# A change to a kernel

A Trainium2 kernel in Tile for eight cores. Each change is traced through the code before it is run; then its result is given, and at the end why.

## The reference

~~~python
import numpy as np
import jax
import jax.numpy as jnp
def _softmax(x, axis=-1):
    return jax.nn.softmax(x, axis=axis)
def _gelu(x):
    return jax.nn.gelu(x, approximate=True)
def _silu(x):
    return jax.nn.silu(x)
def _sigmoid(x):
    return jax.nn.sigmoid(x)
def _layernorm(x, axis=-1, eps=1e-05):
    m = jnp.mean(x, axis=axis, keepdims=True)
    v = jnp.var(x, axis=axis, keepdims=True)
    return (x - m) / jnp.sqrt(v + eps)
def _scatter_add(tgt, idx, src, axis=0):
    return tgt.at[idx].add(src)
def _segment_sum(src, seg, n):
    return jax.ops.segment_sum(src, seg, n)
kernel_name = 'mk_adj_seq_d1_adj_r2_ac45ef'
def setup_float32(seed: int=0):
    np.random.seed(seed)
    _w = jnp.asarray
    def _rec_inputs():
        import jax
        import jax.numpy as jnp
        _gk = jax.random.key(0)
        x = -0.0005207 + 1.001 * jax.random.normal(jax.random.fold_in(_gk, 1), (8, 2048, 128), jnp.float32)
        _w = (1.0 + jnp.arange(2048, dtype=jnp.float32)) ** (-0.5)
        _w = _w / _w.mean()
        _pij = jnp.clip(0.000976562 * _w[:, None] * _w[None, :], 0.0, 1.0)
        _a = jax.random.uniform(jax.random.fold_in(_gk, 2), (8, 2048, 2048)) < _pij
        _a = jnp.logical_or(_a, jnp.eye(2048, dtype=bool))
        _af = _a.astype(jnp.float32)
        _af = _af * jax.random.uniform(jax.random.fold_in(_gk, 3), (8, 2048, 2048), jnp.float32, 0.05, 1)
        adj = _af
        return (x, adj)
    x, adj = _rec_inputs()
    def _L0_gnn_setup():
        import jax, jax.numpy as jnp
        import numpy as np
        ALPHA = 0.2
        key = jax.random.key(0)
        ks = jax.random.split(key, 6)
        B, N, F_IN, F_OUT = (4, 2048, 128, 128)
        return {'input': jax.random.normal(ks[0], (B, N, F_IN), dtype=jnp.float32), 'adj': jax.random.uniform(ks[1], (B, N, N), dtype=jnp.float32), 'W': jax.random.normal(ks[2], (F_IN, F_OUT), dtype=jnp.float32) * (np.sqrt(2.0) / np.sqrt(F_IN)), 'a1': jax.random.normal(ks[3], (F_OUT, 1), dtype=jnp.float32) * 0.1, 'a2': jax.random.normal(ks[4], (F_OUT, 1), dtype=jnp.float32) * 0.1, 'bias': jax.random.normal(ks[5], (N, F_OUT), dtype=jnp.float32) * 0.02}
    _L0_gnn_all = _L0_gnn_setup()
    _L0_gnn_in = {k: v for k, v in _L0_gnn_all.items() if k in ('W', 'a1', 'a2', 'bias')}
    del _L0_gnn_all
    return {'x': x, 'adj': adj, 'L0_gnn_W': _L0_gnn_in['W'], 'L0_gnn_a1': _L0_gnn_in['a1'], 'L0_gnn_a2': _L0_gnn_in['a2'], 'L0_gnn_bias': _L0_gnn_in['bias']}
def reference_float32(x, adj, L0_gnn_W, L0_gnn_a1, L0_gnn_a2, L0_gnn_bias):
    import jax
    import jax.numpy as jnp
    def _L0_gnn_ref(input, adj, W, a1, a2, bias):
        import jax, jax.numpy as jnp
        import numpy as np
        ALPHA = 0.2
        h = jnp.einsum('bnf,fo->bno', input, W)
        f1 = h @ a1
        f2 = h @ a2
        e = f1 + jnp.swapaxes(f2, 1, 2)
        e = jnp.where(e >= 0, e, ALPHA * e)
        attention = jax.nn.softmax(adj * e, axis=1)
        h_prime = jnp.einsum('bij,bjo->bio', attention, h) + bias[None, :, :]
        return h_prime + input
    x = _L0_gnn_ref(x, adj, L0_gnn_W, L0_gnn_a1, L0_gnn_a2, L0_gnn_bias)
    return x
_drawn_inputs = setup_float32
def setup_float32(seed=0):
    import zlib
    import numpy as np
    out = dict(_drawn_inputs(seed))
    spreads = {}
    factors = {'L0_gnn_a1': 3.197, 'L0_gnn_a2': 2.793, 'L0_gnn_bias': 2.837}
    for name, (base, spread) in spreads.items():
        noise = np.random.default_rng([zlib.crc32(name.encode()), seed]).standard_normal(out[name].shape)
        drawn = base * np.exp(spread * noise) if base else spread * noise
        out[name] = jnp.asarray(drawn.astype(out[name].dtype))
    for name, factor in factors.items():
        out[name] = (out[name] * factor).astype(out[name].dtype)
    return out
def setup_inputs():
    return {k: jnp.asarray(v).astype(jnp.bfloat16) for k, v in setup_float32(0).items()}
def reference(**inputs):
    out = reference_float32(**{k: v.astype(jnp.float32) for k, v in inputs.items()})
    return jax.tree.map(lambda v: v.astype(jnp.bfloat16), out)
~~~

## The kernel

This version passes the check below.

~~~python
from contextlib import ExitStack
from concourse import mybir, bass
from concourse.masks import make_identity
from concourse.replica_groups import get_cc_xor_peer_info
B, N, F = 8, 2048, 128
P = 128
NT = N // P
NC, CW = 4, 512
BF = mybir.dt.bfloat16
FH = mybir.dt.float16
F32 = mybir.dt.float32
ACT = mybir.ActivationFunctionType
ALU = mybir.AluOpType
AX = mybir.AxisListType
ET = mybir.EngineType
KIND = "RRRRTTTTTTTTTTTT"
ADD = "DMPDMMMPPPDMPDPP"
XHAT = "AAAAAAAADDADDDDD"
ORDER = ("u0 u1 u2 t1 p0 u4 u6 u8 p1 u5 p2 t3 u3 r0 r1 p3 u7 p4 r2 u14 r3 p5 u9 r4 p6 "
         "u11 p7 r5 p8 r6 u12 u10 p9 r7 p10 r8 u15 p11 p12 r9 u13 r10 p13 p14 r11 r12 r13 p15 r14 r15")
POOL = "m1 a2 m4 a2 m5 a8 m6 a8 a7 a7 a9 m11 a9 a12 a14 a12 a15 a14 a15"
GATE = [-1, -1, -1, 0, 1, 3, 3, 4, 5, 7, 8, 8, 8, 8]
BIAS_AFTER = 8
UBUFS = 7
Z_LO, Z_HI, F_MAX = 1e-25, 1e25, 200.0
def input_shard_spec():
    return {
        "x": (("core_a", "core_b", "hbm"), None, None),
        "adj": (("core_a", "core_b", "hbm"), None, None),
    }
def safe_y(nc, epool, wpool, spool, yps, ops, adj_sb, KIND, col, block, xT, xj, wsp, f2, ident, take_y):
    H = N // 2
    f1 = [epool.tile([P, H], F32, name=f"f1f{h}", tag="u") for h in range(2)]
    for c in range(4):
        ps = yps.tile([P, 512], F32, name="f1g", tag=f"y{c}")
        for h in range(2):
            nc.tensor.matmul(ps[:], lhsT=wsp[:, 0, h:h + 1].to_broadcast([P, P]), rhs=xT[:, 512 * c:512 * c + 512],
                             start=(h == 0), stop=(h == 1))
        nc.vector.tensor_copy(out=f1[c // 2][:, 512 * (c % 2):512 * (c % 2) + 512], in_=ps[:])
    y = [yps.tile([P, 512], F32, name=f"yf{c}", tag=f"y{c}") for c in range(4)]
    for jt in range(NT):
        j = col[jt]
        m = spool.tile([P, 4], F32, name="m")
        z = spool.tile([P, 4], F32, name="zf")
        s, Pt = [], wpool.tile([P, N], BF, name="Pf", tag="Pt", bufs=4)
        for h in range(2):
            e = epool.tile([P, H], F32, name="ef", tag="u")
            nc.vector.tensor_scalar(out=e[:], in0=f1[h][:], scalar1=f2[:, j:j + 1], scalar2=None, op0=ALU.add)
            nc.vector.scalar_tensor_tensor(out=e[:], in0=e[:], scalar=0.2, in1=e[:], op0=ALU.mult, op1=ALU.max)
            if KIND[jt] == "T":
                a = adj_sb[jt][:, H * h:H * h + H]
            else:
                ps = ops.tile([P, H], BF, name="aTf", tag="o3")
                for t in range(8):
                    nc.tensor.transpose(ps[:, t * P:(t + 1) * P], block(jt, 8 * h + t), ident[:])
                a = ps[:]
            nc.vector.tensor_tensor(out=e[:], in0=a, in1=e[:], op=ALU.mult)
            nc.vector.tensor_reduce(out=m[:, h:h + 1], in_=e[:], axis=AX.X, op=ALU.max)
            s.append(e)
        nc.vector.tensor_tensor(out=m[:, 2:3], in0=m[:, 0:1], in1=m[:, 1:2], op=ALU.max)
        nc.vector.tensor_scalar(out=m[:, 3:4], in0=m[:, 2:3], scalar1=-1.0, scalar2=None, op0=ALU.mult)
        for h in range(2):
            nc.scalar.activation(out=Pt[:, H * h:H * h + H], in_=s[h][:], func=ACT.Exp, bias=m[:, 3:4], accum_out=z[:, h:h + 1])
        nc.vector.tensor_tensor(out=z[:, 2:3], in0=z[:, 0:1], in1=z[:, 1:2], op=ALU.add)
        nc.vector.reciprocal(out=z[:, 3:4], in_=z[:, 2:3])
        xh = spool.tile([P, F], BF, name="xf", tag="xh")
        nc.vector.tensor_scalar(out=xh[:], in0=xj[:, j, :], scalar1=z[:, 3:4], scalar2=None, op0=ALU.mult)
        for c in range(4):
            nc.tensor.matmul(y[c][:], lhsT=xh[:], rhs=Pt[:, 512 * c:512 * c + 512], start=(jt == 0), stop=(jt == NT - 1))
    for c in range(4):
        take_y(c, y)
def kernel(tc, ins, outs):
    nc = tc.nc
    x, adj = ins["x"], ins["adj"]
    W, a1, a2, bias = ins["L0_gnn_W"], ins["L0_gnn_a1"], ins["L0_gnn_a2"], ins["L0_gnn_bias"]
    out = outs[0]
    with ExitStack() as stack:
        cpool = stack.enter_context(tc.sbuf_pool(name="const", bufs=1))
        epool = stack.enter_context(tc.sbuf_pool(name="ework", bufs=UBUFS))
        wpool = stack.enter_context(tc.sbuf_pool(name="work", bufs=3))
        spool = stack.enter_context(tc.sbuf_pool(name="small", bufs=4))
        yps = stack.enter_context(tc.psum_pool(name="yps", bufs=1))
        psum = stack.enter_context(ExitStack())
        aps = psum.enter_context(tc.psum_pool(name="aps", bufs=2))
        xT = cpool.tile([P, N], BF, name="xT")
        xj = cpool.tile([P, NT, F], BF, name="xj")
        Wsb = cpool.tile([P, F], BF, name="Wsb")
        a12 = cpool.tile([P, 2], BF, name="a12")
        bi = cpool.tile([P, NT, F], BF, name="bi")
        adj_v = adj[0].rearrange("(t p) j -> p t j", p=P)
        loads, col = [], {}
        for k in range(NT):
            last = next((l for l in reversed(loads) if l[0] == "R"), None)
            if KIND[k] == "R" and last is not None and len(last[1]) == 1:
                last[1].append(k)
                continue
            loads.append((KIND[k], [k], sum(1 if l[0] == "T" else 2 for l in loads)))
        adj_sb = {}
        for i, (kind, tiles, c0) in enumerate(loads):
            tl = cpool.tile([P, N * len(tiles)], BF, name=f"adj{i}")
            for h, k in enumerate(tiles):
                adj_sb[k], col[k] = tl, c0 + h
        def load(i):
            kind, tiles, c0 = loads[i]
            src = adj[0][:, P * c0:P * (c0 + len(tiles))]
            dst = adj_sb[tiles[0]]
            if kind == "T":
                return nc.sync.dma_start_transpose(out=dst[:], in_=src)
            return nc.sync.dma_start(out=dst[:].rearrange("p (t w) -> p t w", t=NT), in_=src.rearrange("(t p) j -> p t j", p=P))
        nc.sync.dma_start(out=Wsb[:], in_=W[:, :])
        nc.sync.dma_start_transpose(out=xT[:], in_=x[0])
        nc.scalar.dma_start(out=a12[:, 0:1], in_=a1[:, :])
        nc.gpsimd.dma_start(out=a12[:, 1:2], in_=a2[:, :])
        ident = cpool.tile([P, P], BF, name="ident")
        make_identity(nc, ident[:])
        f08 = cpool.tile([P, N], FH, name="f08")
        f02 = cpool.tile([P, N], FH, name="f02")
        f12 = cpool.tile([P, NT, 2], F32, name="f12")
        f2 = f12[:, :, 1]
        f2n = cpool.tile([P, NT], F32, name="f2n")
        wz = cpool.tile([P, 512], BF, name="wz")
        Z = cpool.tile([P, NT], F32, name="Z")
        wact = cpool.tile([P, 1], F32, name="wact")
        WT = cpool.tile([P, F], BF, name="WT")
        wsp = cpool.tile([P, 2, 2], BF, name="wsp")
        yT = cpool.tile([P, N], BF, name="yT")
        ones = cpool.tile([P, 1], BF, name="ones")
        flg = cpool.tile([1, 1], mybir.dt.int32, name="flg")
        every = cpool.tile([P, B, NT * F], BF, name="every")
        sync_on = lambda d, m: tc.add_manual_dep(
            d.ins, m.ins.name, mybir.DependencyInfo(mybir.DependencyClass.Sync, mybir.DependencyReason.DATA), reason="pace the loads")
        with tc.manual_schedule(engines={ET.PE, ET.DVE, ET.Activation, ET.Pool, ET.SP}):
            for i in range(len(loads)):
                if GATE[i] < 0:
                    load(i)
            nc.vector.memset(wz[:], 0.0)
            nc.scalar.activation(out=wact[:], in_=wz[:, 0:1], func=ACT.Exp)
            warm = aps.tile([P, 512], F32, name="warm", tag="aT")
            def warm_mm(n, w=512):
                for _ in range(n):
                    nc.tensor.matmul(warm[:, 0:w], lhsT=wz[:, 0:P], rhs=wz[:, 0:w], start=True, stop=True)
            warm_mm(4)
            wt_ps = yps.tile([P, F], BF, name="wt_ps", tag="y0")
            nc.tensor.transpose(wt_ps[:], Wsb[:], ident[:])
            warm_mm(2)
            nc.vector.tensor_copy(out=WT[:], in_=wt_ps[:])
            wa_ps = yps.tile([P, 2], F32, name="wa_ps", tag="y1")
            nc.tensor.matmul(wa_ps[:], lhsT=WT[:], rhs=a12[:], start=True, stop=True)
            warm_mm(4)
            nc.vector.tensor_copy(out=wsp[:, :, 0], in_=wa_ps[:])
            nc.vector.tensor_tensor(out=wsp[:, :, 1], in0=wa_ps[:], in1=wsp[:, :, 0], op=ALU.subtract)
            f2_ps = aps.tile([P, NT, 2, 2], F32, name="f2_ps", tag="aT")
            f1_ps = [yps.tile([P, 512], F32, name=f"f1_{c}", tag=f"y{(c + 2) % 4}") for c in range(4)]
            for c in range(4):
                for h in range(2):
                    nc.tensor.matmul(f1_ps[c][:], lhsT=wsp[:, 0, h:h + 1].to_broadcast([P, P]), rhs=xT[:, 512 * c:512 * c + 512],
                                     start=(h == 0), stop=(h == 1))
                if c == 1:
                    for jt in range(NT):
                        nc.tensor.matmul(f2_ps[:, jt], lhsT=xT[:, P * jt:P * jt + P], rhs=wsp[:], start=True, stop=True)
            def evac(eng, dst, c, scale):
                if eng is nc.vector:
                    eng.tensor_scalar(out=dst[:, 512 * c:512 * c + 512], in0=f1_ps[c][:], scalar1=scale, scalar2=None, op0=ALU.mult)
                else:
                    eng.activation(out=dst[:, 512 * c:512 * c + 512], in_=f1_ps[c][:], func=ACT.Copy, scale=scale)
            evac(nc.vector, f08, 0, 0.8)
            evac(nc.scalar, f08, 1, 0.8)
            nc.vector.tensor_reduce(out=f12[:], in_=f2_ps[:], axis=AX.X, op=ALU.add)
            nc.vector.tensor_scalar(out=f2n[:], in0=f2, scalar1=-0.8, scalar2=None, op0=ALU.mult)
            evac(nc.vector, f08, 2, 0.8)
            evac(nc.scalar, f08, 3, 0.8)
            for c in range(4):
                evac(nc.scalar, f02, c, 0.2)
            bad = cpool.tile([P, 3 * NT], BF, name="bad")
            lim = cpool.tile([P, 3 * NT], F32, name="lim")
            def flag(lo, hi, sl, src):
                nc.vector.tensor_scalar(out=lim[:, sl], in0=src, scalar1=hi, scalar2=lo, op0=ALU.min, op1=ALU.max)
                nc.vector.tensor_tensor(out=bad[:, sl], in0=lim[:, sl], in1=src, op=ALU.not_equal)
            nc.gpsimd.memset(ones[:], 1.0)
            flag(-F_MAX, F_MAX, slice(NT, 3 * NT), f12[:].rearrange("p t a -> p (t a)"))
            xj_ps = [yps.tile([P, 8, F], BF, name=f"xj_ps{h}", tag=f"y{h + 2}") for h in range(2)]
            def st_x():
                for h in range(2):
                    for jt in range(8):
                        o = P * (8 * h + jt)
                        nc.tensor.transpose(xj_ps[h][:, jt, :], xT[:, o:o + P], ident[:])
                    nc.scalar.copy(out=xj[:, 8 * h:8 * h + 8, :], in_=xj_ps[h][:])
            us, ss, aTs, Pts, xhs, halves = {}, {}, {}, {}, {}, {}
            def st_u(jt):
                c = col[jt]
                u = us[jt] = epool.tile([P, N], FH, name="u", tag="u")
                nc.vector.tensor_scalar(out=u[:], in0=f08[:], scalar1=f2n[:, c:c + 1], scalar2=f2[:, c:c + 1],
                                        op0=ALU.max, op1=ALU.add)
                if ADD[jt] == "D":
                    nc.vector.tensor_tensor(out=u[:], in0=u[:], in1=f02[:], op=ALU.add)
            def st_a(jt):
                h = halves[jt] = halves.get(jt, -1) + 1
                sl = slice(1024 * h, 1024 * h + 1024)
                nc.gpsimd.tensor_tensor(out=us[jt][:, sl], in0=us[jt][:, sl], in1=f02[:, sl], op=ALU.add)
            def st_dma(jt):
                nc.gpsimd.dma_start(out=us[jt][:], in_=f02[:], accum_op=ALU.add)
            def block(jt, t):
                _, tiles, c0 = next(l for l in loads if jt in l[1])
                o = P * (len(tiles) * t + col[jt] - c0)
                return adj_sb[jt][:, o:o + P]
            def st_t(jt):
                if KIND[jt] == "T":
                    aTs[jt] = adj_sb[jt][:]
                elif jt not in aTs:
                    aT = aps.tile([P, N], BF, name="aT", tag="aT")
                    for t in range(NT):
                        nc.tensor.transpose(aT[:, t * P:(t + 1) * P], block(jt, t), ident[:])
                    aTs[jt] = aT[:]
            def st_m(jt):
                s = ss[jt] = wpool.tile([P, N], FH, name="s")
                m = nc.vector.tensor_tensor(out=s[:], in0=aTs[jt], in1=us[jt][:], op=ALU.mult)
                for i, after in enumerate(GATE):
                    if after == jt:
                        sync_on(load(i), m)
                if jt == BIAS_AFTER:
                    d = nc.sync.dma_start(out=bi[:].rearrange("p (c k) f -> p c (k f)", c=4),
                                          in_=bias[:, :].rearrange("(c p k) f -> p c (k f)", c=4, k=4))
                    sync_on(d, m)
            def st_e(jt):
                Pt = Pts[jt] = wpool.tile([P, N], BF, name="Pt", tag="Pt", bufs=4)
                nc.scalar.activation(out=Pt[:], in_=ss[jt][:], func=ACT.Exp, accum_out=Z[:, jt:jt + 1])
            def st_r(jt):
                rz = spool.tile([P, 1], F32, name="rz")
                nc.vector.reciprocal(out=rz[:], in_=Z[:, jt:jt + 1])
                xh = xhs[jt] = spool.tile([P, F], BF, name="xh", tag="xh")
                if XHAT[jt] == "D":
                    nc.vector.tensor_scalar(out=xh[:], in0=xj[:, col[jt], :], scalar1=rz[:], scalar2=None, op0=ALU.mult)
                else:
                    nc.scalar.activation(out=xh[:], in_=xj[:, col[jt], :], func=ACT.Copy, scale=rz[:])
            y = []
            def st_y(jt):
                for c in range(4):
                    nc.tensor.matmul(y[c][:], lhsT=xhs[jt][:], rhs=Pts[jt][:, 512 * c:512 * c + 512],
                                     start=(jt == 0), stop=(jt == NT - 1))
            pool_order = POOL.split()
            cc = None
            for tok in ORDER.split():
                op, k = tok[0], int(tok[1:])
                if op == "r" and k == NT - 1:
                    break
                if op == "u":
                    st_u(k)
                elif op == "t":
                    st_t(k)
                elif op == "p":
                    st_t(k)
                    st_m(k)
                    st_e(k)
                    if k == 0:
                        st_x()
                        y += [yps.tile([P, 512], F32, name=f"y{c}", tag=f"y{c}") for c in range(4)]
                else:
                    st_r(k)
                    st_y(k)
                while pool_order and int(pool_order[0][1:]) in us:
                    pt = pool_order.pop(0)
                    (st_a if pt[0] == "a" else st_dma)(int(pt[1:]))
                if cc is None and not pool_order and tok == "p15":
                    cc = stack.enter_context(tc.collective(replica_groups=[list(range(8))], shared_outs=[every[:]], sems=13))
            psum.close()
            with tc.psum_pool(name="ops", bufs=1) as ops:
                o_ps = {}
                def start_rows(c):
                    o = o_ps[c] = ops.tile([P, 512], F32, name=f"o{c}", tag=f"o{c}")
                    nc.tensor.matmul(o[:], lhsT=ident[:], rhs=bi[:, 4 * c:4 * c + 4, :], start=True, stop=False, skip_group_check=True)
                    for k in range(4):
                        nc.tensor.matmul(o[:, k * P:(k + 1) * P], lhsT=xT[:, 512 * c + k:512 * c + 512:4], rhs=ident[:],
                                         start=False, stop=False, skip_group_check=True)
                def rows(c):
                    for k in range(4):
                        nc.tensor.matmul(o_ps[c][:, k * P:(k + 1) * P], lhsT=yT[:, 512 * c + k:512 * c + 512:4], rhs=Wsb[:],
                                         start=False, stop=(k == 3), skip_group_check=True)
                def copy(c, dst, src):
                    if c % 2 == 0:
                        nc.scalar.copy(out=dst, in_=src)
                    else:
                        nc.vector.tensor_copy(out=dst, in_=src)
                def take_y(c, y):
                    copy(c, yT[:, 512 * c:512 * c + 512], y[c][:])
                for c in range(3):
                    start_rows(c)
                st_r(NT - 1)
                flag(Z_LO, Z_HI, slice(0, NT), Z[:])
                st_y(NT - 1)
                fl = ops.tile([1, 3 * NT], F32, name="fl", tag="o3")
                nc.tensor.matmul(fl[:], lhsT=ones[:], rhs=bad[:], start=True, stop=True)
                take_y(0, y)
                take_y(1, y)
                with nc.allow_low_precision(reason="a count of at most 6144 is exact"):
                    nc.vector.tensor_reduce(out=flg[:], in_=fl[:], axis=AX.X, op=ALU.add)
                take_y(2, y)
                take_y(3, y)
                unsafe = nc.values_load(flg[0:1, 0:1], engines=[ET.PE, ET.DVE, ET.Activation], min_val=0, max_val=P * 3 * NT)
                with tc.If(unsafe > 0):
                    safe_y(nc, epool, wpool, spool, yps, ops, adj_sb, KIND, col, block, xT, xj, wsp, f2, ident, take_y)
                start_rows(3)
                for c in range(4):
                    rows(c)
                    copy(c, every[:, 0, 512 * c:512 * c + 512], o_ps[c][:])
        out_v = out.rearrange("b (c p k) f -> p c b (k f)", c=4, k=4)
        pieces = [((1,), 0, 4)] + [(w, c, c + 1) for w in ((4, 5), (2, 3), (6, 7)) for c in range(4)]
        for arm in tc.SwitchCoreId([ET.Pool, ET.SP], n=128):
            rank = arm.logical % 8
            info = {r: get_cc_xor_peer_info(arm.logical - rank + r, r) for r in range(1, 8)}
            if rank:
                to = info[rank]
                for c in range(NC):
                    sl = slice(CW * c, CW * c + CW)
                    sem = next(cc.sems[i] for i, (who, lo, hi) in enumerate(pieces) if rank in who and lo <= c < hi)
                    cc.remote_dma(every[:, rank, sl], every[:, 0, sl], remote_sem=sem,
                                  pid=to.peer_pid, routing_id=to.peer_routing_id, dma_engine_mask=to.peer_dma_mask)
            else:
                cc.wait_entry_barrier(synchronizes=[])
                def write(who, lo, hi):
                    for b in who:
                        nc.sync.dma_start(out=out_v[:, lo:hi, b, :],
                                          in_=every[:, b, CW * lo:CW * hi].rearrange("p (c w) -> p c w", c=hi - lo))
                write((0,), 0, 2)
                write((0,), 2, 4)
                for i, (who, lo, hi) in enumerate(pieces):
                    n = (hi - lo) * sum(bin(info[r].peer_dma_mask).count("1") for r in who)
                    cc.wait_inc(cc.sems[i], n, acquire=[every[:, who[0]:who[-1] + 1, CW * lo:CW * hi]])
                    write(who, lo, hi)
~~~

## The check

Each version is built for the chip and then run in the instruction-level simulator with its race detector on. The run must end, and the outputs must be finite and agree with the reference within bounds. A version can fail by a data race, a semaphore race, a deadlock, NaN or inf, wrong values, a read of memory that it has not written, or a refusal by the build. The simulator fills memory that was never written with NaN and refuses most reads of bytes that still belong to an earlier tile. Tile gives a tile its slot at its first write; tiles of one tag take their slots in the order in which the code first writes them, while other ready work may be reordered; a deadlock over slots is found when the kernel is built. The race detector takes semaphore waits and drains, with what follows from them, as order. Queue order serves between TensorE's matmuls and transposes, except in the row-tile case below; on another engine it does not order a compute instruction's write after an earlier compute instruction's read, whatever the distance. It also counts as data races, when nothing orders them, two engines on one PSUM bank and 32-partition quadrant, reads included; two matmuls from different row tiles of one tiling mode into one bank and quadrant; and two Pool instructions in which different Q7 cores both read or both write the same 16 partitions, the cores being counted from each operand's start partition. A wait on an engine's compute instruction covers its earlier compute instructions. Most reads of SBUF or PSUM bytes last written under another tensor's name are refused, padding included.

## Change 1, to the kernel above

~~~diff
--- before.py
+++ after.py
@@ -16,13 +16,13 @@
 KIND = "RRRRTTTTTTTTTTTT"
 ADD = "DMPDMMMPPPDMPDPP"
 XHAT = "AAAAAAAADDADDDDD"
-ORDER = ("u0 u1 u2 t1 p0 u4 u6 u8 p1 u5 p2 t3 u3 r0 r1 p3 u7 p4 r2 u14 r3 p5 u9 r4 p6 "
-         "u11 p7 r5 p8 r6 u12 u10 p9 r7 p10 r8 u15 p11 p12 r9 u13 r10 p13 p14 r11 r12 r13 p15 r14 r15")
+ORDER = ("u0 f0 u1 u2 d0 t1 p0 u4 u6 u8 p1 u5 p2 t3 u3 d3 r0 r1 p3 u7 p4 r2 u14 r3 p5 u9 r4 p6 "
+         "u11 p7 r5 p8 r6 u12 u10 d10 p9 r7 p10 r8 u15 p11 p12 r9 u13 d13 r10 p13 p14 r11 r12 r13 p15 r14 r15")
 POOL = "m1 a2 m4 a2 m5 a8 m6 a8 a7 a7 a9 m11 a9 a12 a14 a12 a15 a14 a15"
 GATE = [-1, -1, -1, 0, 1, 3, 3, 4, 5, 7, 8, 8, 8, 8]
 BIAS_AFTER = 8
 UBUFS = 7
-Z_LO, Z_HI, F_MAX = 1e-25, 1e25, 200.0
+Z_MAX, F_MAX = 1e25, 200.0
 def input_shard_spec():
     return {
         "x": (("core_a", "core_b", "hbm"), None, None),
@@ -119,12 +119,13 @@
         f2 = f12[:, :, 1]
         f2n = cpool.tile([P, NT], F32, name="f2n")
         wz = cpool.tile([P, 512], BF, name="wz")
-        Z = cpool.tile([P, NT], F32, name="Z")
+        zr = cpool.tile([P, NT + 1, 2], F32, name="zr")
+        zs = cpool.tile([P, 1], F32, name="zs")
         wact = cpool.tile([P, 1], F32, name="wact")
         WT = cpool.tile([P, F], BF, name="WT")
         wsp = cpool.tile([P, 2, 2], BF, name="wsp")
         yT = cpool.tile([P, N], BF, name="yT")
-        ones = cpool.tile([P, 1], BF, name="ones")
+        ones = cpool.tile([P, 1], F32, name="ones")
         flg = cpool.tile([1, 1], mybir.dt.int32, name="flg")
         every = cpool.tile([P, B, NT * F], BF, name="every")
         sync_on = lambda d, m: tc.add_manual_dep(
@@ -171,13 +172,13 @@
             evac(nc.scalar, f08, 3, 0.8)
             for c in range(4):
                 evac(nc.scalar, f02, c, 0.2)
-            bad = cpool.tile([P, 3 * NT], BF, name="bad")
-            lim = cpool.tile([P, 3 * NT], F32, name="lim")
-            def flag(lo, hi, sl, src):
-                nc.vector.tensor_scalar(out=lim[:, sl], in0=src, scalar1=hi, scalar2=lo, op0=ALU.min, op1=ALU.max)
-                nc.vector.tensor_tensor(out=bad[:, sl], in0=lim[:, sl], in1=src, op=ALU.not_equal)
             nc.gpsimd.memset(ones[:], 1.0)
-            flag(-F_MAX, F_MAX, slice(NT, 3 * NT), f12[:].rearrange("p t a -> p (t a)"))
+            nc.gpsimd.memset(zr[:, 0, :], 0.0)
+            far = cpool.tile([P, NT, 2], F32, name="far")
+            def st_flag():
+                nc.vector.tensor_tensor(out=far[:], in0=f12[:], in1=f12[:], op=ALU.mult)
+                nc.vector.tensor_scalar(out=far[:], in0=far[:], scalar1=F_MAX ** 2, scalar2=1e30, op0=ALU.is_gt, op1=ALU.mult)
+                nc.vector.tensor_reduce(out=zr[:, 0, 0:1], in_=far[:].rearrange("p t a -> p (t a)"), axis=AX.X, op=ALU.add)
             xj_ps = [yps.tile([P, 8, F], BF, name=f"xj_ps{h}", tag=f"y{h + 2}") for h in range(2)]
             def st_x():
                 for h in range(2):
@@ -191,12 +192,12 @@
                 u = us[jt] = epool.tile([P, N], FH, name="u", tag="u")
                 nc.vector.tensor_scalar(out=u[:], in0=f08[:], scalar1=f2n[:, c:c + 1], scalar2=f2[:, c:c + 1],
                                         op0=ALU.max, op1=ALU.add)
-                if ADD[jt] == "D":
-                    nc.vector.tensor_tensor(out=u[:], in0=u[:], in1=f02[:], op=ALU.add)
             def st_a(jt):
                 h = halves[jt] = halves.get(jt, -1) + 1
                 sl = slice(1024 * h, 1024 * h + 1024)
                 nc.gpsimd.tensor_tensor(out=us[jt][:, sl], in0=us[jt][:, sl], in1=f02[:, sl], op=ALU.add)
+            def st_d(jt):
+                nc.vector.tensor_tensor(out=us[jt][:], in0=us[jt][:], in1=f02[:], op=ALU.add)
             def st_dma(jt):
                 nc.gpsimd.dma_start(out=us[jt][:], in_=f02[:], accum_op=ALU.add)
             def block(jt, t):
@@ -223,15 +224,15 @@
                     sync_on(d, m)
             def st_e(jt):
                 Pt = Pts[jt] = wpool.tile([P, N], BF, name="Pt", tag="Pt", bufs=4)
-                nc.scalar.activation(out=Pt[:], in_=ss[jt][:], func=ACT.Exp, accum_out=Z[:, jt:jt + 1])
+                nc.scalar.activation(out=Pt[:], in_=ss[jt][:], func=ACT.Exp, accum_out=zr[:, 1 + jt, 0:1])
             def st_r(jt):
-                rz = spool.tile([P, 1], F32, name="rz")
-                nc.vector.reciprocal(out=rz[:], in_=Z[:, jt:jt + 1])
+                rz = zr[:, 1 + jt, 1:2]
+                nc.vector.reciprocal(out=rz, in_=zr[:, 1 + jt, 0:1])
                 xh = xhs[jt] = spool.tile([P, F], BF, name="xh", tag="xh")
                 if XHAT[jt] == "D":
-                    nc.vector.tensor_scalar(out=xh[:], in0=xj[:, col[jt], :], scalar1=rz[:], scalar2=None, op0=ALU.mult)
+                    nc.vector.tensor_scalar(out=xh[:], in0=xj[:, col[jt], :], scalar1=rz, scalar2=None, op0=ALU.mult)
                 else:
-                    nc.scalar.activation(out=xh[:], in_=xj[:, col[jt], :], func=ACT.Copy, scale=rz[:])
+                    nc.scalar.activation(out=xh[:], in_=xj[:, col[jt], :], func=ACT.Copy, scale=rz)
             y = []
             def st_y(jt):
                 for c in range(4):
@@ -245,6 +246,10 @@
                     break
                 if op == "u":
                     st_u(k)
+                elif op == "f":
+                    st_flag()
+                elif op == "d":
+                    st_d(k)
                 elif op == "t":
                     st_t(k)
                 elif op == "p":
@@ -284,22 +289,22 @@
                     copy(c, yT[:, 512 * c:512 * c + 512], y[c][:])
                 for c in range(3):
                     start_rows(c)
+                nc.vector.tensor_reduce(out=zs[:], in_=zr[:, 0:NT, :].rearrange("p t a -> p (t a)"), axis=AX.X, op=ALU.add)
+                fl = ops.tile([1, 1], F32, name="fl", tag="o3")
+                nc.tensor.matmul(fl[:], lhsT=ones[:], rhs=zs[:], start=True, stop=False)
                 st_r(NT - 1)
-                flag(Z_LO, Z_HI, slice(0, NT), Z[:])
+                for h in range(2):
+                    nc.tensor.matmul(fl[:], lhsT=ones[:], rhs=zr[:, NT, h:h + 1], start=False, stop=(h == 1))
+                nc.vector.tensor_scalar(out=flg[:], in0=fl[:], scalar1=Z_MAX, scalar2=None, op0=ALU.is_le)
                 st_y(NT - 1)
-                fl = ops.tile([1, 3 * NT], F32, name="fl", tag="o3")
-                nc.tensor.matmul(fl[:], lhsT=ones[:], rhs=bad[:], start=True, stop=True)
-                take_y(0, y)
-                take_y(1, y)
-                with nc.allow_low_precision(reason="a count of at most 6144 is exact"):
-                    nc.vector.tensor_reduce(out=flg[:], in_=fl[:], axis=AX.X, op=ALU.add)
-                take_y(2, y)
-                take_y(3, y)
-                unsafe = nc.values_load(flg[0:1, 0:1], engines=[ET.PE, ET.DVE, ET.Activation], min_val=0, max_val=P * 3 * NT)
-                with tc.If(unsafe > 0):
+                for c in range(4):
+                    take_y(c, y)
+                safe = nc.values_load(flg[0:1, 0:1], engines=[ET.PE, ET.DVE, ET.Activation], min_val=0, max_val=1)
+                with tc.If(safe < 1, preferred_fallthrough_block=False):
                     safe_y(nc, epool, wpool, spool, yps, ops, adj_sb, KIND, col, block, xT, xj, wsp, f2, ident, take_y)
-                start_rows(3)
                 for c in range(4):
+                    if c == 3:
+                        start_rows(3)
                     rows(c)
                     copy(c, every[:, 0, 512 * c:512 * c + 512], o_ps[c][:])
         out_v = out.rearrange("b (c p k) f -> p c b (k f)", c=4, k=4)
@@ -317,6 +322,10 @@
             else:
                 cc.wait_entry_barrier(synchronizes=[])
                 def write(who, lo, hi):
+                    if hi - lo == 1:
+                        nc.sync.dma_start(out=out_v[:, lo, who[0]:who[-1] + 1, :],
+                                          in_=every[:, who[0]:who[-1] + 1, CW * lo:CW * hi])
+                        return
                     for b in who:
                         nc.sync.dma_start(out=out_v[:, lo:hi, b, :],
                                           in_=every[:, b, CW * lo:CW * hi].rearrange("p (c w) -> p c w", c=hi - lo))
~~~

### Trace

1. Hunks in order:
 - `ORDER` gains `f0`, `d0`, `d3`, `d10`, `d13`. `Z_LO`/`Z_HI` become `Z_MAX`.
 - `Z` becomes `zr` [P,17,2] fp32, `zs` [P,1] is new, and `ones` turns fp32.
 - `flag`, `bad` and `lim` go. A Pool memset of `zr[:, 0, :]`, the tile `far` [P,16,2] and `st_flag` come.
 - The "D" add leaves `st_u` for `st_d`.
 - `st_e` accumulates into `zr[:, 1 + jt, 0:1]`, and `st_r` writes the reciprocal to `zr[:, 1 + jt, 1:2]` (tag `rz` gone).
 - The dispatch learns `f` and `d`.
 - The tail gets a three-matmul group in `fl` [1,1] (tag `o3`), an `is_le` into `flg`, an inverted `If`, and a later `start_rows(3)`.
 - One-chunk output pieces become one DMA for two batches.

2. Does every "D" tile still get its add, once and before use? `ADD = "DMPDMMMPPPDMPDPP"` has D at 0, 3, 10 and 13, and the four `d` tokens match. Order: `u0 … d0 t1 p0`; `u3 d3 … p3`; `u10 d10 p9 … p10`; `u13 d13 r10 p13`. Each lies between its `u` and its `p`. `POOL` names 1, 2, 4, 5, 6, 7, 8, 9, 11, 12, 14 and 15, none of them D, so no tile is added to twice.

3. Can the moved adds close a slot cycle in tag `u` (7 slots)? The order of `u` and `p` tokens is unchanged. At `u5` the tiles 0, 1, 2, 4, 6, 8 and 5 have been made, and 0 and 1 have already been consumed by `p0` and `p1`. At `u9`, after `p5`, the live ones are 6, 8, 7, 14 and 9. `st_d` needs only its own `u` and `f02`. The four `evac(nc.scalar, f02, c, 0.2)` calls stand before the loop on ScalarE and need only `f1_ps`. VectorE therefore never waits here on something queued behind itself.

4. Are all bytes of `zr` written before the wide read? `zs` reads `zr[:, 0:NT, :]`, entries 0 to 15. Entry 0 column 1 comes from `nc.gpsimd.memset(zr[:, 0, :], 0.0)`, and column 0 from that memset and then the `st_flag` reduce. Entries 1 to 15 hold jt = 0 to 14: column 0 from `st_e`, column 1 from `st_r`. The loop breaks only at `r15`, and `r14` precedes it, so every jt up to 14 has both. Entry 16 is read only by the later matmuls on `zr[:, NT, h:h + 1]`, after `p15` and `st_r(NT - 1)` in the code. No NaN bytes enter the sum.

5. Is the Pool memset ordered against VectorE's write of the same word? Both are accesses to one tile, `zr`, and Tile tracks write-after-write and generates the semaphore. `manual_schedule` fixes the engine order; the `sync_on` edges in it are additions for pacing, and the rest of the kernel has no hand-written waits. On Pool the neighbours are the `ones` memset and the `u` adds, on other bytes, all starting at partition 0, so a core meets only its own partitions.

6. `st_flag` runs three VectorE steps over `far`: square, compare-and-scale in place, reduce to [P,1]. Each reads what the previous one wrote; the Trainium skill warns that the DRAIN does not make a same-engine read-after-write safe, so a wait is needed. The tile is `far` throughout, so the dependency is visible to Tile. `far` has one producer chain and no second use, which excludes a late overwrite. In `st_r` the reciprocal and its use as pointer scalar have the same form, again through one tile; `rz` is a [P,1] slice, legal as `scale` and as `scalar1`, and fp32.

7. Is the `fl` group legal and sound? lhsT `ones` and rhs `zs` are both fp32 in SBUF, K = 128, M = 1, N = 1, output one fp32 in PSUM. The first has `start=True`, the next `start=False, stop=False`, the last `stop=True`. On PE, only these three touch the `o3` bank in that window: `start_rows` for c = 0 to 2 uses `o0` to `o2`, and `y` sits in the `yps` banks. No other `start` clears the group's bits. The Trainium skill states that clearing reaches only the bank written, so the open `y` groups keep theirs.

8. Bank conflicts at the tail: VectorE reads `fl` while PE runs `st_y(NT - 1)` in the y banks, which are different banks. `start_rows(3)` takes tag `o3` again and must wait for the release of `fl`, whose last reader is the `is_le`. `safe_y` takes `o3` for `aTf` between the two, inside the `If`. Could the one-slot tag lock? PE's later `o3` work needs VectorE's `is_le`, which itself needs three earlier PE matmuls, and VectorE's reads of each earlier `aTf`, which need earlier PE transposes: no cycle. PSUM counts four `yps` banks plus four `ops` banks, 8.

9. Numbers. f1 and f2 have a spread of about 5, far below 200, so entry 0 is 0. Most adjacency values are 0, giving exp(0) = 1, so Z is at least in the hundreds. The largest exponent is a few tens, so Z stays near 1e16 or below. Reciprocals are below 1. The total over 128 partitions stays below 1e25, `is_le` gives 1, and `safe < 1` is false. Taken by itself, the comparison is false for a NaN or inf, which is the side of the safe path. Output dtype int32 of 1.0 is 1, inside `max_val=1`. The former reduce needed `allow_low_precision` because it accumulated into int32; the new int32 write is a comparison, not an accumulation, and the remaining reduces write fp32.

10. `preferred_fallthrough_block=False` is an argument whose definition is not printed; its effect cannot be checked here. The condition itself is of the plain form `rv < n`.

11. Rows tail: for c = 0 to 2 the banks were seeded before; at c = 3 `start_rows(3)` precedes `rows(3)`. Each `rows(c)` ends with `stop` at k = 3, then `copy` reads it. `yT` is written by `take_y` for all four c before the `If`.

12. Output DMA: `out_v[:, lo, 4:6, :]` is [128, 2, 512], and `every[:, 4:6, 512*lo:512*hi]` is [128, 2, 512], batch before column on both sides. The first trip, `((1,), 0, 4)`, has width 4 and takes the old path, as do the own-batch writes of width 2. The last piece is (6,7) with c = 3, columns 1536 to 2048. The wait before each names `acquire=[every[:, who[0]:who[-1] + 1, …]]`, the exact bytes read. The partition step stays in dim 0. There are 1 + 12 = 13 pieces for `sems=13`, untouched.

13. Space: out go `Z` 64, `bad` 96, `lim` 192 and four `rz` slots; in come `zr` 136, `far` 128 and `zs` 4 bytes. The sum does not grow.

14. Weighing: no fault was found. The riskiest new access is the wide read of `zr` shared by Pool, ScalarE and VectorE; the memset of entry 0 and `r14` ahead of the break close it. The unseen `If` argument is the residue. The forecast is that the version passes.

Verdict before the run: it passes the check (chance of passing: 86 in 100).

### Result

The version passed the check.

## Why change 1 passed

A near version gave wrong values:

~~~text
AssertionError: relative error 2.726288e-02 > 2e-2
assert 0.027262876326799232 < 0.02
~~~

From that version to this one:

~~~diff
--- before.py
+++ after.py
@@ -18,5 +18,5 @@
 XHAT = "AAAAAAAADDADDDDD"
 ORDER = ("u0 f0 u1 u2 d0 t1 p0 u4 u6 u8 p1 u5 p2 t3 u3 d3 r0 r1 p3 u7 p4 r2 u14 r3 p5 u9 r4 p6 "
-         "u11 p7 r5 p8 r6 u12 u10 d10 p9 r7 p10 r8 u15 p11 p12 r9 u13 r10 p13 p14 r11 r12 r13 p15 r14 r15")
+         "u11 p7 r5 p8 r6 u12 u10 d10 p9 r7 p10 r8 u15 p11 p12 r9 u13 d13 r10 p13 p14 r11 r12 r13 p15 r14 r15")
 POOL = "m1 a2 m4 a2 m5 a8 m6 a8 a7 a7 a9 m11 a9 a12 a14 a12 a15 a14 a15"
 GATE = [-1, -1, -1, 0, 1, 3, 3, 4, 5, 7, 8, 8, 8, 8]
@@ -108,6 +108,6 @@
                 return nc.sync.dma_start_transpose(out=dst[:], in_=src)
             return nc.sync.dma_start(out=dst[:].rearrange("p (t w) -> p t w", t=NT), in_=src.rearrange("(t p) j -> p t j", p=P))
+        nc.sync.dma_start(out=Wsb[:], in_=W[:, :])
         nc.sync.dma_start_transpose(out=xT[:], in_=x[0])
-        nc.scalar.dma_start(out=Wsb[:], in_=W[:, :])
         nc.scalar.dma_start(out=a12[:, 0:1], in_=a1[:, :])
         nc.gpsimd.dma_start(out=a12[:, 1:2], in_=a2[:, :])
~~~

The easiest place to break was the split of the VectorE add out of `st_u`. In the first kernel `if ADD[jt] == "D":` added `f02` on the spot. After the change that test is gone, and each D tile gets its add only if `ORDER` holds a `d` token for it. The D positions in `ADD` are 0, 3, 10 and 13, and the passing `ORDER` has `d0`, `d3`, `d10` and `d13`, each between its `u` and its `p`.

The near version lacks `d13`: it reads `u13 r10 p13`, and `POOL` names no 13. Tile 13 was then max(0.8·f1, −0.8·f2) + f2 without the 0.2·f1 that makes it the leaky ReLU of f1 + f2. The bytes are written and every dependency is satisfied, so neither a NaN nor a race appears. One source tile of 16 gets wrong exponents, which fits the small miss in the message, `relative error 2.726288e-02 > 2e-2`. The message names no tile; the link rests on the differing line. The only other difference is that the load of `Wsb` moves from `nc.scalar`, after the transposing load of `xT`, to `nc.sync` before it; the same bytes reach the same tile either way. The two edits together gave the pass; no run with the token alone is shown.

The deciding rule comes from the code: nothing checks `ORDER` against `ADD`.

On a chip. No chip run of this version is shown, and a pass in the simulator leaves that open.

The trace in hindsight. Step 2 decided it: it matched the four D positions with the four `d` tokens and showed `POOL` covers the other twelve tiles. The last step named the wide read of `zr` as riskiest, whereas the near version failed at the adds.

Step 5 is false in "the rest of the kernel has no hand-written waits": the code calls `cc.wait_entry_barrier(synchronizes=[])` and declares counts with `cc.wait_inc(cc.sems[i], n, ...)`. Its finding on `zr` does not depend on that.

Step 4 is too narrow in "Entry 16 is read only by the later matmuls": `st_r(NT - 1)` reads its column 0 in the reciprocal and its column 1 as `rz`. Both bytes are written before those reads, so the conclusion stands.

Step 10 rested on a definition not printed; the pass settles that the build takes `preferred_fallthrough_block=False` and that the simulated run is right with it.

To carry over. When an operation is moved out of a helper into tokens of a schedule string, list every index that used to receive it and find exactly one token for each, between the producer's token and the consumer's. An omitted in-place add leaves written, ordered bytes, so neither a race nor an unwritten read shows it; where the values stay finite, as here, it is the value comparison that can.
